# A change to a kernel

A Trainium2 kernel in raw Bass. Each change is traced through the code before it is run; then its result is given, and at the end why.

## The inputs

From the reference program:

~~~python
kernel_name = 'mk_early_fusion_d1_tok_img768_r4_188ae3'
~~~

The reference program's inputs, by name, type and shape:

~~~text
x: float32 [8, 3, 112, 112]
txt: float32 [8, 128, 192]
L0_tok_W: float32 [768, 192]
L0_tok_b: float32 [192]
L0_tok_positions: float32 [1, 192, 14, 14]
L0_tok_cls_embedding: float32 [1, 1, 192]
L0_attn_e: float32 [2, 512, 192]
L0_attn_p: float32 [2, 512, 192]
L0_attn_ln_w: float32 [192]
L0_attn_W_qk: float32 [12, 192]
L0_attn_W_o: float32 [192, 2304]
L0_attn_wte: float32 [50257, 192]
L0_ffn_gate_w: float32 [192, 16]
L0_ffn_gate_b: float32 [16]
L0_ffn_bias: float32 [16]
L0_ffn_Wu: float32 [16, 192, 128]
L0_ffn_bu: float32 [16, 128]
L0_ffn_Wg: float32 [16, 192, 128]
L0_ffn_bg: float32 [16, 128]
L0_ffn_Wd: float32 [16, 128, 192]
L0_ffn_bd: float32 [16, 192]
L0_ffn_sWu: float32 [192, 128]
L0_ffn_sbu: float32 [128]
L0_ffn_sWg: float32 [192, 128]
L0_ffn_sbg: float32 [128]
L0_ffn_sWd: float32 [128, 192]
L0_ffn_sbd: float32 [192]
~~~

## The kernel

This version passes the check below. Parts that the changes do not touch are left out, as marked.

~~~python
import math
from contextlib import ExitStack
import numpy as np
import concourse.bass as bass
from concourse import mybir
F32 = mybir.dt.float32
F32R = mybir.dt.float32r
BF16 = mybir.dt.bfloat16
ALU = mybir.AluOpType
ACT = mybir.ActivationFunctionType
AX = mybir.AxisListType
P = 128
EPS = 1e-5
MASKED = -1e30
NEVER = -3e38
class Tally:
    def __init__(self, sem):
        self.sem, self.base, self.n = sem, 0, 0
    @property
    def at(self):
        return self.base + self.n
    def mark(self, ins):
        ins.then_inc(self.sem, 1)
        self.n += 1
def early_fusion_kernel(nc, x, txt, tok_W, tok_b, tok_pos, tok_cls, ln_w, W_qk, W_o, wte,
                        gate_w, gate_b, bias, experts, bdown, rows, out):
    PAIRS, _, KX, _ = x.shape
    B = 2 * PAIRS
    NTXT, _, E = txt.shape
    NPOS = 49
    NIMG = 1 + NPOS
    S = NIMG + NTXT
    TAIL = S - P
    NH = W_qk.shape[1] // 2
    EB = E - P
    V = wte.shape[0]
    NW, _, WX = experts.shape
    NE = NW - 1
    HID = P
    GRP = 4
    UPB = NH // GRP
    UPP = 2 * UPB
    SP = P + 64
    CW = 2 * S
    TT = 2 * TAIL
    COLS = [(0, P), (CW - P, P), (P, TT)]
    NCH = NH * E // P
    SCALE = float(E) ** -0.5
    WROWS = V // P
    WR = 14
    NCHUNK = WROWS // WR
    WREST = V - P * WROWS
    assert TAIL <= 64 and EB == 64 and WX == 4 * HID + E + 2 and WROWS == WR * NCHUNK and NH == GRP * UPB
    assert PAIRS == 4 and KX == 6 and NPOS <= 64
    NT = 3 * PAIRS
    TG = NE // 2
    TOPK = 4
    ROUTE = 2.5
    KEPT = 8
    WAH0 = 3
    RING = 4
    STEPS = NW
    with ExitStack() as ctx:
        def sb(name, shape, dt=F32):
            return ctx.enter_context(nc.sbuf_tensor(name, shape, dt))
        def sem(name):
            return ctx.enter_context(nc.semaphore(name))
        bank = [ctx.enter_context(nc.psum_tensor(f"bank{n}", [P, 512], F32)) for n in range(8)]
# ... lines 69 to 83 left out
        tokb = sb("tokb", [P, E])
        sizes = (("area_a", 2 * NH * SP), ("area_b", 2 * NH * SP), ("area_o", NCH * CW), ("area_w", 2 * WR * E),
                 ("area_k", KEPT * WX))
        with ExitStack() as plain:
            area_a, area_b, area_o, area_w, area_k = [plain.enter_context(nc.sbuf_tensor(n, [P, c], F32)) for n, c in sizes]
        round_a, round_b, round_o, round_w, round_k = [ctx.enter_context(nc.sbuf_tensor(n + "_r", [P, c], F32R))
                                                       for n, c in sizes]
        def part_of(area, at, *shape):
            n = 1
            for d in shape[1:]:
                n *= d
            names = "abcd"[:len(shape) - 1]
            dims = {c: d for c, d in zip(names, shape[1:])}
            return area[0:shape[0], at:at + n].rearrange(f"p ({' '.join(names)}) -> p {' '.join(names)}", **dims)
        woT = sb("woT", [P, NCH, E])
        w2 = sb("w2", [P, 2, NH])
        w2a, w2b = w2[:, 0], w2[:, 1]
        ROWS = [slice(0, 64), slice(64, P)]
        SIDE = [bank[n][:, 0:2 * P] for n in range(2)]
        SIDE_TAIL = [bank[n][:, 2 * P:2 * P + S] for n in range(2)]
# ... lines 104 to 111 left out
        R = sb("R", [P, NT, E])
# ... lines 113 to 129 left out
        pT1 = sb("pT1", [P, GRP, TAIL])
        oT = part_of(area_o, 0, P, NCH, CW)
        ximg = area_o[:, 0:PAIRS * KX * P].rearrange("p (i k t) -> p i k t", i=PAIRS, k=KX)
        wbar = sb("wbar", [P, 3, E])
        wrest = sb("wrest", [P, E])
        avg = sb("avg", [P, 2])
        cbc = sb("cbc", [P, E])
        xf = hin[:].rearrange("p b c e -> p (b c e)").rearrange("p (i t e) -> p i t e", i=PAIRS, t=3)
        lg = sb("lg", [P, 3, NE])
        mx = sb("mx", [P, 3])
        sc = sb("sc", [P, 3, NE])
        ebase = sb("ebase", [P, 3, NE])
        sel = sb("sel", [P, 3, NE])
        gs = sb("gs", [P, 3, TG])
        top8 = sb("top8", [P, 3, 8])
        above = sb("above", [P, 3, NE])
        tied = sb("tied", [P, 3, NE])
        room = sb("room", [P, 3])
        PAD = 8
        scan = sb("scan", [P, 2, 3, PAD + NE])
        wts = sb("wts", [P, NT, NW])
        emb_bank = [bank[n] for n in (6, 5, 4, 7)]
        in_a = area_a.shape[1] // WX
        def expert_at(e, plain):
            kept, a, b = (area_k, area_a, area_b) if plain else (round_k, round_a, round_b)
            region, n = (kept, e) if e < KEPT else (a, e - KEPT) if e < KEPT + in_a else (b, e - KEPT - in_a)
            return region[:, n * WX:(n + 1) * WX]
        def wx(e):
            return expert_at(e, True)
        wah_early = sb("wah_early", [P, WAH0, 2, HID], F32R)
        wah_late = part_of(round_o, 0, P, NW - WAH0, 2, HID)
        def wah(e):
            return wah_early[:, e] if e < WAH0 else wah_late[:, e - WAH0]
        def wa(e):
            return wx(e)[:, 0:2 * HID].rearrange("p (c k) -> p c k", c=2)
        def wb(e):
            return wx(e)[:, 2 * HID:4 * HID].rearrange("p (c k) -> p c k", c=2)
        def wal(e):
            return expert_at(e, False)[:, 0:2 * HID].rearrange("p (c k) -> p c k", c=2)
        def wbs(e):
            return expert_at(e, False)[:, 2 * HID:4 * HID].rearrange("p (c k) -> p c k", c=2)
        def wdn(e):
            return wx(e)[:, 4 * HID:4 * HID + E]
        def bcol(e, c):
            return wx(e)[:, 4 * HID + E + c:4 * HID + E + c + 1]
        wbt = sb("wbt", [P, 2, 2, HID], F32R)
        at = (NW - KEPT - in_a) * WX
# ... lines 177 to 201 left out
        xnT_psum = sem("xnT_psum")
        xnT_ready = sem("xnT_ready")
        qa_ready = sem("qa_ready")
        qb_ready = sem("qb_ready")
# ... lines 206 to 214 left out
        pv_done = sem("pv_done")
        ot_act = sem("ot_act")
        ot_dve = sem("ot_dve")
        wo_done = sem("wo_done")
        proj_read = sem("proj_read")
        wte_in = [sem("wte_in_even"), sem("wte_in_odd")]
# ... lines 221 to 258 left out
        def _(sp):
            TM = P - NIMG
            def text_in(n, b0, b1):
                sp.dma_start(hin[NIMG:P, b0:b1, 0, :], txt[0:TM, b0:b1, :]).then_inc(s_text[n], 16)
                sp.dma_start(hin[0:TAIL, b0:b1, 1, :], txt[TM:NTXT, b0:b1, :]).then_inc(s_text[n], 16)
# ... lines 264 to 272 left out
            for k in range(2):
                sp.dma_start(htail[TAIL * k:TAIL * k + TAIL, :, :], txt[TM:NTXT, k::2, :]).then_inc(s_text[1], 16)
            sp.dma_start(woT[:], W_o).then_inc(s_wo, 16)
            sp.dma_start(gwa[:], gate_w[0:P, :]).then_inc(s_small2, 16)
            sp.dma_start(gwb[:], gate_w[P:2 * P, :]).then_inc(s_small2, 16)
# ... lines 278 to 281 left out
            for e in range(KEPT):
                sp.dma_start(wx(e), experts[e]).then_inc(w_in[e], 16)
            sp.wait_ge(scores_of[1], UPP * PAIRS)
            for e in range(KEPT, NW):
                sp.dma_start(wx(e), experts[e]).then_inc(w_in[e], 16)
# ... lines 287 to 300 left out
        def _(pool):
# ... lines 302 to 350 left out
            def rstd(n, count):
                pool.wait_ge(var_ready, count)
                pool.tensor_tensor(rs[:, 0:n], ve[:, 0:n], mhalf[:, 0:n], ALU.pow).then_inc(rstd_ready, 1)
            def add_rows(c):
                side = c % 2
                if c >= 2:
                    pool.wait_ge(wte_in[side], 16 * (c // 2))
                    pool.dma_start(wacc[:, side], wte_v[c], accum_op=ALU.add,
                                   max_dma_last_dim=4 * WR * E // 2).then_inc(wte_in[side], 16)
                else:
                    pool.dma_start(wacc[:, side], wte_v[c]).then_inc(wte_in[side], 16)
# ... lines 362 to 380 left out
            def x_low_a(i):
                pool.wait_ge(xfT_act, 4 * i + 2)
                pool.tensor_tensor(xal[:, i % 2], fa, xah[:, i % 2].bitcast(F32), ALU.subtract).then_inc(x_low, 1)
            def x_low_b(i):
                pool.wait_ge(xfT_act, 4 * i + 4)
                pool.tensor_tensor(xbl[:, i % 2], fb, xbh[:, i % 2].bitcast(F32), ALU.subtract).then_inc(x_low, 1)
            def exps_of_gates(i, part, parts):
                if part == 0:
                    pool.wait_ge(nmx_ready, i + 1)
                at = slice(NE // parts * part, NE // parts * (part + 1))
                done = pool.tensor_tensor(sc[:, :, at], ebase[:, :, at], lg[:, :, at], ALU.pow)
                if part == parts - 1:
                    done.then_inc(gexp, 1)
            def w_low(e):
                pool.wait_ge(wh_ready, 2 * e + 1)
                pool.tensor_tensor(wal(e), wa(e), wah(e).bitcast(F32), ALU.subtract).then_inc(wal_ready, 1)
# ... lines 397 to 402 left out
            w_low(2)
            pool.wait_ge(scores_of[1], UPP * PAIRS)
            pool.memset(wT[:], 0.0).then_inc(wT_zero, 1)
            for i in range(PAIRS):
# ... lines 407 to 422 left out
        def _(act):
# ... lines 424 to 428 left out
            def turn_out(b, bt):
                act.wait_ge(xnT_psum, bt + 1)
                act.activation(xa[:, b, :], bank[7][:, 0:SP], ACT.Copy).then_inc(xnT_ready, 1)
                act.activation(xb[0:64, b, :], bank[7][0:64, SP:2 * SP], ACT.Copy)
                act.activation(xb[64:P, b, :], bank[7][0:64, SP:2 * SP], ACT.Copy).then_inc(xnT_ready, 1)
            def exps(u, U):
                sl = u % 2
                for k in range(2):
                    act.wait_ge(max_of[k], U + 1)
                    for j in range(2):
                        n = 2 * k + j
                        act.activation(pm[:, sl, n, :], SIDE[k][:, j * P:(j + 1) * P], ACT.Exp,
                                       bias=nmax[:, sl, n:n + 1], accum_out=psums[:, sl, n:n + 1])
                    act.activation(pt[:, sl, k, :], SIDE_TAIL[k], ACT.Exp, bias=nmax[:, sl, 4 + k:5 + k],
                                   accum_out=psums[:, sl, 4 + k:5 + k]).then_inc(exp_of[k], 1)
            def prob_out(u, U):
                act.wait_ge(turned_main, U + 1)
                at = 0 if u < UPB else TAIL
                act.activation(pT0[:, :, at:at + P], bank[2][:, :].rearrange("p (j t) -> p j t", j=GRP),
                               ACT.Copy).then_inc(probT_main, 1)
            def mix_out(u, U):
                g, b = u % UPB, u // UPB
                act.wait_ge(pv_done, 3 * U + 2)
                act.activation(oT[:, 6 * g:6 * g + 2, b * S:(b + 1) * S],
                               bank[4][:, 0:2 * S].rearrange("p (j t) -> p j t", j=2), ACT.Copy).then_inc(ot_act, 1)
            def queries_b(b, bt, groups):
                for g in groups:
                    for h in range(GRP * g, GRP * g + GRP):
                        side = ROWS[h % GRP // 2]
                        last = act.activation(qb[side, b, :, h, :], xb[side, b, :].rearrange("p (c t) -> p c t", c=3),
                                              ACT.Copy, scale=w2b[side, h:h + 1])
                    last.then_inc(qb_ready, 1)
            turn_out(0, 0)
            act.wait_ge(xnT_ready, 2)
            act.wait_ge(s_w2, 1)
            queries_b(0, 0, [0])
# ... lines 465 to 468 left out
            def features_a(i):
                act.wait_ge(xfT_psum, 2 * i + 1)
                act.activation(fa, bank[7][:, 0:CW], ACT.Copy).then_inc(xfT_act, 1)
                act.activation(xah[:, i % 2], bank[7][:, 0:CW], ACT.Copy).then_inc(xfT_act, 1)
            def features_b(i):
                act.wait_ge(xfT_psum, 2 * i + 2)
                act.activation(fb, bank[7][:, 0:CW], ACT.Copy).then_inc(xfT_act, 1)
                act.activation(xbh[:, i % 2], bank[7][:, 0:CW], ACT.Copy).then_inc(xfT_act, 1)
            def rows_out(i):
                act.wait_ge(wT_psum, i + 1)
                act.wait_ge(wT_zero, 1)
                act.activation(wT[0:NW, i % 2, :], bank[7][0:NW, 0:CW], ACT.Copy).then_inc(wT_ready, 1)
            def w_high(e):
                act.wait_ge(w_in[e], 16)
                act.activation(wah(e), wa(e), ACT.Copy).then_inc(wh_ready, 1)
                if e >= 2:
                    act.wait_ge(wbs_ready, e - 1)
                act.activation(wbt[:, e % 2], wb(e), ACT.Copy, scale=sign[:, 0:1]).then_inc(wh_ready, 1)
            def silu(n, e):
                sl = n % 2
                act.wait_ge(up_ready, n + 1)
                if n >= 2:
                    act.wait_ge(hid_ready, n - 1)
                act.activation(sil[:, sl, :], bank[sl][:, 0:CW], ACT.Silu, bias=bcol(e, 0)).then_inc(silu_ready, 1)
            def pair(i, last):
                U = UPP * i
                for u in range(UPP - 1):
                    exps(u + 1, U + u + 1)
                    if u >= 1:
                        mix_out(u - 1, U + u - 1)
                    prob_out(u, U + u)
                    if i == 0 and u < UPB:
                        act.wait_ge(xnT_ready, 4)
                        queries_b(1, 1, [u])
                    if u == 4 and not last:
                        turn_out(0, 2 * i + 2)
                    if u == 3 and last:
                        w_high(0)
                    if u == 4 and last:
                        features_a(0)
                        w_high(1)
                    if u == 4 and not last:
                        act.wait_ge(xnT_ready, 4 * i + 6)
                        queries_b(0, 2 * i + 2, [0])
                mix_out(4, U + 4)
                prob_out(5, U + 5)
                if last:
                    features_b(0)
                if not last:
                    turn_out(1, 2 * i + 3)
                if not last:
                    exps(0, U + 6)
                mix_out(5, U + 5)
                if not last:
                    act.wait_ge(xnT_ready, 4 * i + 8)
                    queries_b(0, 2 * i + 2, [1, 2])
                    queries_b(1, 2 * i + 3, range(UPB))
            for i in range(PAIRS - 1):
                pair(i, False)
            pair(PAIRS - 1, True)
            w_high(2)
            act.wait_ge(nmx_ready, 1)
            act.activation(sc[:], lg[:], ACT.Exp).then_inc(gexp, 1)
            rows_out(0)
            act.wait_ge(wo_done, 2 * PAIRS)
            for i in range(PAIRS):
                for k in range(STEPS):
                    silu(STEPS * i + k, k)
                    if i == 0 and k + WAH0 < NW:
                        w_high(k + WAH0)
                    if i + 1 < PAIRS:
                        if k == 3:
                            features_a(i + 1)
                        if k == 4:
                            features_b(i + 1)
                        if k == 14:
                            rows_out(i + 1)
            act.wait_ge(out_read, 3 * PAIRS)
            act.dma_start(out[PAIRS - 1, :, 2, :], R[:, 3 * PAIRS - 1, :]).then_inc(last_out, 16)
        @block.tensor
        def _(pe):
            def embed(i):
                pe.wait_ge(s_x[i], 16)
                for k in range(KX):
                    last = pe.matmul(emb_bank[i][:, 0:E], ximg[:, i, k, :], wtok[:, k, :], start=(k == 0), stop=(k == KX - 1))
                last.then_inc(s_embps, 1)
            def keep_awake(count):
                for _ in range(count):
                    pe.matmul(bank[0][:, 0:E], wrest[:, 0:P], wrest[:], start=True, stop=True)
            pe.wait_ge(pool_own, 4)
            keep_awake(6)
# ... lines 560 to 563 left out
            def turn_in(b, bt, i):
                pe.wait_ge(z_ready, 2 * i + b + 1)
                if i == 1:
                    pe.wait_ge(s_hin, PAIRS)
                if not isinstance(bt, int) or bt:
                    pe.wait_ge(xnT_ready, 2 * bt)
                pe.transpose(bank[7][:, 0:P], z[:, b, 0, 0:P], ident[:])
                pe.transpose(bank[7][:, P:SP], z[0:64, b, 1, 0:P], ident[0:64, 0:64])
                pe.transpose(bank[7][0:64, SP:SP + P], z[:, b, 0, P:E], ident[:])
                pe.transpose(bank[7][0:64, SP + P:2 * SP], z[0:64, b, 1, P:E], ident[0:64, 0:64]).then_inc(xnT_psum, 1)
            def scores(u, U):
                g, b = u % UPB, u // UPB
                h = GRP * g
                mains = [m.rearrange("p (j t) -> p j t", j=2) for m in SIDE]
                splits = [m.rearrange("p (j c t) -> p j c t", j=2, c=2) for m in SIDE]
                for k in range(2):
                    at = slice(h + 2 * k, h + 2 * k + 2)
                    if U:
                        pe.wait_ge(exp_of[k], U)
                    pe.matmul(splits[k], xa[:, b, 0:P], qa[:, b, 0:2, at, :].rearrange("p c j t -> p j c t"),
                              start=True, stop=False, skip_group_check=True)
                    pe.matmul(SIDE_TAIL[k], qa[:, b, 2, at, :].rearrange("p j t -> p (j t)"), xa[:, b, 0:S],
                              start=False, stop=False, skip_group_check=True)
                for k in range(2):
                    pe.matmul(mains[k], identb[:], cmask[:].rearrange("p (a t) -> p a t", a=1).broadcast_to([P, 2, P]),
                              start=False, stop=False, skip_group_check=True)
                    pe.matmul(SIDE_TAIL[k][:, P:S], identb[:], tmask[:, 0:TAIL], start=False, stop=False,
                              skip_group_check=True)
                for k in range(2):
                    at, side = slice(h + 2 * k, h + 2 * k + 2), ROWS[k]
                    pe.matmul(splits[k], xb[side, b, 0:P], qb[side, b, 0:2, at, :].rearrange("p c j t -> p j c t"),
                              start=False, stop=True, skip_group_check=True)
                for k in range(2):
                    at, side = slice(h + 2 * k, h + 2 * k + 2), ROWS[k]
                    pe.matmul(SIDE_TAIL[k], qb[side, b, 2, at, :].rearrange("p j t -> p (j t)"), xb[side, b, 0:S],
                              start=False, stop=True, skip_group_check=True).then_inc(scores_of[k], 1)
            def queries_in(bt, g):
                pe.wait_ge(qa_ready, UPB * bt + g + 1)
                pe.wait_ge(qb_ready, UPB * bt + g + 1)
            def turn_probs(u, U):
                sl = u % 2
                pe.wait_ge(prob_main, U + 1)
                for j in range(GRP):
                    last = pe.transpose(bank[2][:, j * P:(j + 1) * P], pm[:, sl, j, :], ident[:])
                last.then_inc(turned_main, 1)
                pe.wait_ge(prob_tail, U + 1)
                for k in range(2):
                    pe.transpose(bank[3][:, k * P:(k + 1) * P], pt[:, sl, k, 0:P], ident[:])
                    last = pe.transpose(bank[3][0:TAIL, (2 + k) * P:(3 + k) * P], pt[:, sl, k, P:S], ident[:])
                last.then_inc(turned_tail, 1)
            def mix(u, U, i):
                b = u // UPB
                tl = slice(P, S) if b == 0 else slice(0, TAIL)
                pe.wait_ge(probT_main, U + 1)
                pe.wait_ge(probT_tail, 2 * U + 2)
                if u == 0:
                    if not isinstance(i, int) or i:
                        pe.wait_ge(proj_read, 3 * i)
                if U == 0:
                    pe.wait_ge(s_hin, 3)
                if u % UPB == 0:
                    pe.wait_ge(xn_ready, 2 * i + b + 1)
                if U:
                    pe.wait_ge(ot_dve, 2 * U - 1)
                halves = [bank[6][64 * jj:64 * jj + 64, 0:2 * S].rearrange("p (q t) -> p q t", q=2) for jj in range(2)]
                for jj, o in enumerate(halves):
                    pe.matmul(o, xn[:, b, 0, P:E], pT0[:, jj:GRP:2, :], start=True, stop=True)
                for jj, o in enumerate(halves):
                    last = pe.matmul(o[:, :, tl], xn[:, b, 1, P:E], pT1[:, jj:GRP:2, :], start=False,
                                     stop=True, skip_group_check=True)
                last.then_inc(pv_done, 1)
                for q in range(2):
                    if U:
                        pe.wait_ge(*((ot_act, U) if q == 0 else (ot_dve, 2 * U)))
                    o = bank[4 + q][:, 0:2 * S].rearrange("p (j t) -> p j t", j=2)
                    pe.matmul(o, xn[:, b, 0, 0:P], pT0[:, 2 * q:2 * q + 2, :], start=True, stop=True)
                    pe.matmul(o[:, :, tl], xn[:, b, 1, 0:P], pT1[:, 2 * q:2 * q + 2, :], start=False,
                              stop=True, skip_group_check=True).then_inc(pv_done, 1)
            def turn_a(i):
                pe.wait_ge(xf_ready, i + 1)
                if i:
                    pe.wait_ge(wT_ready, i)
                for t, (at, n) in enumerate(COLS):
                    last = pe.transpose(bank[7][:, at:at + n], xf[0:n, i, t, 0:P], ident[0:n, 0:n])
                last.then_inc(xfT_psum, 1)
            def turn_b(i):
                pe.wait_ge(xfT_act, 4 * i + 2)
                for t, (at, n) in enumerate(COLS):
                    last = pe.transpose(bank[7][:, at:at + n], xf[0:n, i, t, P:2 * P], ident[0:n, 0:n])
                last.then_inc(xfT_psum, 1)
            def gate(i):
                pe.wait_ge(xfT_act, 4 * i + 4)
                for t, (at, n) in enumerate(COLS):
                    o = bank[7][0:n, t * NE:(t + 1) * NE]
                    pe.matmul(o, fa[:, at:at + n], gwa[:], start=True, stop=False)
                    last = pe.matmul(o, fb[:, at:at + n], gwb[:], start=False, stop=True)
                last.then_inc(gate_psum, 1)
            def turn_rows(i):
                pe.wait_ge(wts_ready, i + 1)
                for t, (at, n) in enumerate(COLS):
                    last = pe.transpose(bank[7][0:NW, at:at + n], wts[0:n, 3 * i + t, :], ident[0:n, 0:n])
                last.then_inc(wT_psum, 1)
            def project(U, last_pair=False):
                pe.wait_ge(ot_act, U + UPP)
                pe.wait_ge(ot_dve, 2 * (U + UPB))
                for t, (at, n) in enumerate(COLS):
                    if t == 1:
                        pe.wait_ge(ot_dve, 2 * (U + UPP))
                    o = bank[4][:, t * E:(t + 1) * E] if t < 2 else bank[5][0:TT, 0:E]
                    for c in range(NCH):
                        last = pe.matmul(o, oT[:, c, at:at + n], woT[:, c, :], start=(c == 0), stop=(c == NCH - 1))
                    if t >= 1:
                        last.then_inc(wo_done, 1)
                    if t == 1 and last_pair:
                        turn_rows(0)
            turn_in(0, 0, 0)
            turn_in(1, 1, 0)
            pe.wait_ge(s_pad, 1)
            queries_in(0, 0)
            scores(0, 0)
            embed(1)
            def mean():
                pe.wait_ge(wsum_ready, 1)
                pe.wait_ge(wte_rest, 16)
                pe.wait_ge(xnT_ready, 2 * B)
                parts = [wacc[:, 0, r, :] for r in range(4)] + [wrest[:]]
                for o, at, m in ((bank[7][:, 0:1], 0, P), (bank[7][0:64, 1:2], P, 64), (bank[7][64:P, 1:2], P, 64)):
                    for k, part in enumerate(parts):
                        last = pe.matmul(o, part[:, at:at + m], vmean[:], start=(k == 0), stop=(k == len(parts) - 1))
                last.then_inc(avg_psum, 1)
            def mean_projected():
                pe.wait_ge(avg_ready, 1)
                pe.wait_ge(wbar_ready, 1)
                for c in range(3):
                    last = pe.matmul(bank[7][:, E:2 * E], avg[:, c // 2:c // 2 + 1].broadcast_to([P, P]), wbar[:, c, :],
                                     start=(c == 0), stop=(c == 2))
                last.then_inc(c_psum, 1)
            def pair(i, last):
                U = UPP * i
                for u in range(UPP - 1):
                    queries_in(2 * i + (u + 1) // UPB, (u + 1) % UPB)
                    scores(u + 1, U + u + 1)
                    if u >= 1:
                        mix(u - 1, U + u - 1, i)
                    if i == 0 and u == 0:
                        embed(2)
                    if i == 0 and u == 1:
                        pe.wait_ge(xnT_ready, 4)
                        embed(3)
                    if u == 1 and last:
                        mean()
                    if u == 2 and last:
                        mean_projected()
                    turn_probs(u, U + u)
                    if u == 4 and last:
                        turn_a(0)
                    if u == 4 and not last:
                        turn_in(0, 2 * i + 2, i + 1)
                mix(4, U + 4, i)
                turn_probs(5, U + 5)
                if last:
                    turn_b(0)
                if not last:
                    turn_in(1, 2 * i + 3, i + 1)
                    queries_in(2 * i + 2, 0)
                    scores(0, U + 6)
                mix(5, U + 5, i)
                if last:
                    pe.wait_ge(s_small2, 80)
                    gate(0)
                    project(U, True)
                else:
                    project(U)
            pe.wait_ge(s_wo, 16)
            for i in range(PAIRS - 1):
                pair(i, False)
            pair(PAIRS - 1, True)
            def products(dst, c, i, e):
                o, p = dst[:, 0:CW], i % 2
                high, low, both = wah(e)[:, c], wal(e)[:, c], wbs(e)[:, c]
                pe.matmul(o, high, xah[:, p], start=True, stop=False)
                pe.matmul(o, high, xal[:, p], start=False, stop=False)
                pe.matmul(o, low, xah[:, p], start=False, stop=False)
                pe.matmul(o, both, xbh[:, p], start=False, stop=False)
                return pe.matmul(o, both, xbl[:, p], start=False, stop=True)
            def up_gate(n):
                sl, i, e = n % 2, n // STEPS, n % STEPS
                if i == 0:
                    pe.wait_ge(wh_ready, 2 * e + 2)
                    pe.wait_ge(wal_ready, e + 1)
                    pe.wait_ge(wbs_ready, e + 1)
                if e == 0:
                    pe.wait_ge(xfT_act, 4 * i + 4)
                    pe.wait_ge(x_low, 2 * i + 2)
# ... lines 758 to 763 left out
            def out_of(t, n):
                return bank[4][:, t * E:(t + 1) * E] if t < 2 else bank[5][0:n, 0:E]
            def down_biases(i):
                pe.wait_ge(wT_ready, i + 1)
                pe.wait_ge(*((out_read, 3 * i) if i else (proj_read, 3 * PAIRS)))
                for t, (at, n) in enumerate(COLS):
                    pe.matmul(out_of(t, n), wT[:, i % 2, at:at + n], bdx[:], start=(t != 1), stop=False, skip_group_check=True)
            def down(n):
                sl, e = n % 2, n % STEPS
                pe.wait_ge(hid_ready, n + 1)
                for t, (at, rows_) in enumerate(COLS):
                    last = pe.matmul(out_of(t, rows_), hidT[:, sl, at:at + rows_], wdn(e), start=False,
                                     stop=(e == STEPS - 1), skip_group_check=True)
                last.then_inc(down_done, 1)
            up_gate(0)
            for i in range(PAIRS):
                for k in range(STEPS):
# ... lines 781 to 783 left out
                    if i + 1 < PAIRS:
# ... lines 785 to 790 left out
                        if k == 13:
                            turn_rows(i + 1)
                    if k == 0:
                        down_biases(i)
                    down(n)
        @block.vector
        def _(dve):
            own = Tally(dve_own)
            def link(ins):
                own.mark(ins)
                dve.wait_ge(dve_own, own.at)
# ... lines 802 to 813 left out
            def embeds_out(i):
                dve.wait_ge(s_embps, i + 1)
                for half in range(2):
                    rows = slice(64 * half, 64 * half + NPOS)
                    last = dve.tensor_tensor(hin[0:NPOS, 2 * i + half, 0, :], emb_bank[i][rows, 0:E], postab[rows, :], ALU.add)
                last.then_inc(s_hin, 1)
            def stats_begin(tiles, add, done=()):
                n = len(tiles)
                for t, src in enumerate(tiles):
                    if t not in done:
                        own.mark(dve.bn_stats(st[0:src.shape[0], t, :], src))
                dve.wait_ge(dve_own, own.at)
                dve.memset(pause[:], 0.0)
                for t, src in enumerate(tiles):
                    own.mark(dve.bn_aggr(mv[0:src.shape[0], t, :], st[0:src.shape[0], t, :]))
                dve.wait_ge(dve_own, own.at)
                dve.tensor_scalar(ve[:, 0:n], mv[:, 0:n, 1], add, None, ALU.add).then_inc(var_ready, 1)
            def norm_begin(h, done=()):
                stats_begin([h[:, 0, 0, :], h[:, 0, 1, :], h[:, 1, 0, :], h[:, 1, 1, :]], EPS * EPS / (1.0 + EPS), done)
            def norm_end(i, h, batches=range(2)):
                dve.wait_ge(rstd_ready, i + 1)
                for b in batches:
                    for t in range(2):
                        own.mark(dve.tensor_scalar(z[:, b, t, :], h[:, b, t, :], mv[:, 2 * b + t, 0:1],
                                                   rs[:, 2 * b + t:2 * b + t + 1], ALU.subtract, ALU.mult))
                    dve.wait_ge(dve_own, own.at)
                    dve.tensor_tensor(z[:, b], z[:, b], lnw[:].rearrange("p (a e) -> p a e", a=1)
                                      .broadcast_to([P, 2, E]), ALU.mult).then_inc(z_ready, 1)
            def keep(b, i):
                dve.wait_ge(z_ready, 2 * i + b + 1)
                dve.tensor_copy(xn[:, b], z[:, b]).then_inc(xn_ready, 1)
            def queries(b, bt, groups=range(UPB)):
                dve.wait_ge(xnT_ready, 2 * bt + 2)
                for g in groups:
                    heads = slice(GRP * g, GRP * g + GRP)
                    keys = xa[:, b, :].rearrange("p (c a t) -> p c a t", c=3, a=1).broadcast_to([P, 3, GRP, 64])
                    scales = w2a[:, heads].rearrange("p (c j t) -> p c j t", c=1, t=1).broadcast_to([P, 3, GRP, 64])
                    dve.tensor_tensor(qa[:, b, :, heads, :], keys, scales, ALU.mult).then_inc(qa_ready, 1)
            def maxima(u, U):
                sl = u % 2
                for k in range(2):
                    dve.wait_ge(scores_of[k], U + 1)
                    dve.tensor_reduce(nmax[:, sl, 2 * k:2 * k + 2], SIDE[k].rearrange("p (j t) -> p j t", j=2), AX.X,
                                      ALU.max, negate=True)
                    dve.tensor_reduce(nmax[:, sl, GRP + k:GRP + k + 1], SIDE_TAIL[k], AX.X, ALU.max,
                                      negate=True).then_inc(max_of[k], 1)
            def divide(u, U):
                sl = u % 2
                for k in range(2):
                    dve.wait_ge(exp_of[k], U + 1)
                link(dve.reciprocal(rsum[:], psums[:, sl, :]))
                dve.tensor_tensor(pm[:, sl], pm[:, sl],
                                  rsum[:, 0:GRP].rearrange("p (j a) -> p j a", a=1).broadcast_to([P, GRP, P]),
                                  ALU.mult).then_inc(prob_main, 1)
                dve.tensor_tensor(pt[:, sl], pt[:, sl],
                                  rsum[:, GRP:GRP + 2].rearrange("p (j a) -> p j a", a=1).broadcast_to([P, 2, S]),
                                  ALU.mult).then_inc(prob_tail, 1)
            def tails_out(u, U):
                at = P if u < UPB else 0
                dve.wait_ge(turned_tail, U + 1)
                dve.tensor_copy(pT0[:, :, at:at + TAIL], bank[3][:, 0:2 * P].rearrange("p (j t) -> p j t", j=GRP)
                                [:, :, 0:TAIL]).then_inc(probT_tail, 1)
                dve.tensor_copy(pT1[0:TAIL, :, :], bank[3][0:TAIL, 2 * P:4 * P].rearrange("p (j t) -> p j t", j=GRP)
                                [:, :, 0:TAIL]).then_inc(probT_tail, 1)
            def mix_out(u, U):
                g, b = u % UPB, u // UPB
                dve.wait_ge(pv_done, 3 * U + 1)
                dve.tensor_copy(oT[:, 6 * g + 2:6 * g + 6:3, b * S:(b + 1) * S],
                                bank[6][:, 0:2 * S].rearrange("p (q t) -> p q t", q=2)).then_inc(ot_dve, 1)
                dve.wait_ge(pv_done, 3 * U + 3)
                dve.tensor_copy(oT[:, 6 * g + 3:6 * g + 5, b * S:(b + 1) * S],
                                bank[5][:, 0:2 * S].rearrange("p (j t) -> p j t", j=2)).then_inc(ot_dve, 1)
            def residual(i):
                for t in range(3):
                    dve.wait_ge(wo_done, 2 * i + (1 if t < 2 else 2))
                    n, m = COLS[t][1], t // 2
                    src = bank[4][:, t * E:(t + 1) * E] if t < 2 else bank[5][0:n, 0:E]
                    old = hin[:, 2 * i + t, 0, :] if t < 2 else htail[0:n, i, :]
                    dve.scalar_tensor_tensor(out=R[0:n, 3 * i + t, :], in0=src, scalar=nreg[0:n, m:m + 1], in1=old,
                                             op0=ALU.mult, op1=ALU.add).then_inc(proj_read, 1)
            def logits(i):
                dve.wait_ge(gate_psum, i + 1)
                own.mark(dve.tensor_tensor(lg[:, 0:2, :], bank[7][:, 0:2 * NE].rearrange("p (t e) -> p t e", t=2),
                                           gbb[:].rearrange("p (a e) -> p a e", a=1).broadcast_to([P, 2, NE]), ALU.add))
                dve.tensor_tensor(lg[0:TT, 2, :], bank[7][0:TT, 2 * NE:3 * NE], gbb[0:TT, :],
                                  ALU.add).then_inc(gate_ready, 1)
            def tiles_of(i):
                return [R[0:COLS[t][1], 3 * i + t, :] for t in range(3)]
            def correct(i):
                dve.wait_ge(proj_read, 3 * (PAIRS if i > 1 else PAIRS - 1))
                tiles = tiles_of(i)
                for t in range(3):
                    n, m = COLS[t][1], t // 2
                    own.mark(dve.scalar_tensor_tensor(out=tiles[t], in0=cbc[0:n, :], scalar=nnreg[0:n, m:m + 1],
                                                      in1=tiles[t], op0=ALU.mult, op1=ALU.add))
                dve.wait_ge(dve_own, own.at)
                stats_begin(tiles, EPS)
            def experts_in(i):
                dve.wait_ge(rstd_ready, PAIRS + i + 1)
                tiles = tiles_of(i)
                for t in range(3):
                    n = COLS[t][1]
                    dve.tensor_scalar(xf[0:n, i, t, 0:E], tiles[t], mv[0:n, t, 0:1], rs[0:n, t:t + 1],
                                      ALU.subtract, ALU.mult)
                    last = dve.tensor_scalar(xf[0:n, i, t, E:2 * P], tiles[t][:, P:E], mv[0:n, t, 0:1],
                                             rs[0:n, t:t + 1], ALU.subtract, ALU.mult)
                last.then_inc(xf_ready, 1)
            def w_stack(e):
                dve.wait_ge(wh_ready, 2 * e + 2)
                dve.scalar_tensor_tensor(out=wbs(e), in0=wb(e), scalar=upper[:, 0:1],
                                         in1=wbt[:, e % 2].bitcast(F32), op0=ALU.mult, op1=ALU.add).then_inc(wbs_ready, 1)
            def weigh(n):
                m = n - n // STEPS - 1
                dve.wait_ge(silu_ready, n + 1)
                dve.wait_ge(wbc_in[m % RING], 16 * (m // RING + 1))
                dve.tensor_tensor(sil[:, n % 2, :], sil[:, n % 2, :], wbc[:, m % RING, :], ALU.mult).then_inc(weighted, 1)
            def fuse(n):
                sl, e = n % 2, n % STEPS
                dve.wait_ge(gt_ready, n + 1)
                if e:
                    dve.wait_ge(weighted, n - n // STEPS)
                else:
                    dve.wait_ge(silu_ready, n + 1)
                if n >= 2:
                    dve.wait_ge(down_done, n - 1)
                dve.scalar_tensor_tensor(out=hidT[:, sl, :], in0=bank[2 + sl][:, 0:CW], scalar=bcol(e, 1),
                                         in1=sil[:, sl, :], op0=ALU.add, op1=ALU.mult).then_inc(hid_ready, 1)
            def finish(i):
                dve.wait_ge(down_done, STEPS * (i + 1))
                for t in range(3):
                    n = COLS[t][1]
                    src = bank[4][:, t * E:(t + 1) * E] if t < 2 else bank[5][0:n, 0:E]
                    dve.tensor_tensor(R[0:n, 3 * i + t, :], src, R[0:n, 3 * i + t, :], ALU.add).then_inc(out_read, 1)
            dve.wait_ge(s_text[0], 48)
            for t in (1, 3):
# ... lines 949 to 965 left out
            def rows(v, n):
                return v.rearrange("p (t a) -> p t a", a=1).broadcast_to([P, 3, n])
            def softmax_start(i):
                dve.wait_ge(gate_ready, i + 1)
                dve.wait_ge(dve_own, own.at)
                link(dve.tensor_reduce(mx[:], lg[:], AX.X, ALU.max))
                dve.tensor_tensor(lg[:], lg[:], rows(mx[:], NE), ALU.subtract).then_inc(nmx_ready, 1)
            def softmax_end(i):
                dve.wait_ge(gexp, i + 1)
                link(dve.tensor_reduce(mx[:], sc[:], AX.X, ALU.add))
                link(dve.reciprocal(mx[:], mx[:]))
                link(dve.tensor_tensor(sc[:], sc[:], rows(mx[:], NE), ALU.mult))
                link(dve.tensor_tensor(sel[:], sc[:],
                                       rbias[:].rearrange("p (a e) -> p a e", a=1).broadcast_to([P, 3, NE]), ALU.add))
                link(dve.tensor_reduce(gs[:], sel[:].rearrange("p t (g a) -> p t g a", a=2), AX.X, ALU.add))
            def first_four(v, n):
                a, c = above[:, :, 0:n], tied[:, :, 0:n]
                for t in range(3):
                    own.mark(dve.max(out=top8[:, t, :], in_=v[:, t, 0:n]))
                dve.wait_ge(dve_own, own.at)
                fourth = top8[:, :, TOPK - 1:TOPK].broadcast_to([P, 3, n])
# ... lines 987 to 1000 left out
                link(dve.tensor_tensor(a, a, c, ALU.add))
            def choose_groups():
                first_four(gs, TG)
                pairs = above[:, :, 0:TG].rearrange("p t (g a) -> p t g a", a=1).broadcast_to([P, 3, TG, 2])
                link(dve.tensor_tensor(sel[:].rearrange("p t (g a) -> p t g a", a=2),
                                       sel[:].rearrange("p t (g a) -> p t g a", a=2), pairs, ALU.mult))
                link(dve.tensor_scalar(gs[:], above[:, :, 0:TG], -1.0, -NEVER, ALU.add, ALU.mult))
                pairs = gs[:].rearrange("p t (g a) -> p t g a", a=1).broadcast_to([P, 3, TG, 2])
                link(dve.tensor_tensor(sel[:].rearrange("p t (g a) -> p t g a", a=2),
                                       sel[:].rearrange("p t (g a) -> p t g a", a=2), pairs, ALU.add))
            def choose_experts(i):
                first_four(sel, NE)
                dve.scalar_tensor_tensor(out=wts[:, 3 * i:3 * i + 3, 0:NE], in0=above[:], scalar=ROUTE, in1=sc[:], op0=ALU.mult,
                                         op1=ALU.mult).then_inc(wts_ready, 1)
            def pair(i, last, norms, sums=False):
                U = UPP * i
                for u in range(UPP - 1):
                    divide(u, U + u)
                    maxima(u + 1, U + u + 1)
                    if u >= 1:
                        mix_out(u - 1, U + u - 1)
                    if i == 0 and u < 2:
                        embeds_out(2 + u)
                    tails_out(u, U + u)
                    if u == 4 and not last:
                        queries(0, 2 * i + 2, [0])
                    if i == 0 and u < UPB:
                        queries(1, 1, [u])
                    if i == 0 and u == 0:
                        dve.wait_ge(s_text[1], 64)
                        dve.wait_ge(s_hin, 2)
                        norm_begin(hin[:, 2:4])
                    if sums:
                        if u < 3:
                            link(dve.tensor_tensor(wbar[:], woT[:, 0:3, :] if u == 0 else wbar[:],
                                                   woT[:, 3 * u + 3:3 * u + 6, :], ALU.add))
                        else:
                            done = dve.tensor_tensor(wbar[:], wbar[:], woT[:, 3 * u + 3:3 * u + 6, :], ALU.add)
                            if u == 3:
                                link(done)
                            else:
                                done.then_inc(wbar_ready, 1)
                    if last:
# ... lines 1044 to 1060 left out
                    if not last:
                        at = u - (2 if i == 0 else 1)
                        if at in (0, 1):
                            norm_end(i + 1, hin[:, 2 * i + 2:2 * i + 4], [at])
                divide(5, U + 5)
                mix_out(4, U + 4)
                if not last:
                    keep(0, i + 1)
                tails_out(5, U + 5)
                if not last:
                    maxima(0, U + 6)
                mix_out(5, U + 5)
                if not last:
                    queries(0, 2 * i + 2, [1, 2])
                    keep(1, i + 1)
                    queries(1, 2 * i + 3)
                    if norms:
                        norm_begin(hin[:, 2 * i + 4:2 * i + 6])
                else:
                    w_stack(0)
                    w_stack(1)
                    logits(0)
                    softmax_start(0)
                    w_stack(2)
                    softmax_end(0)
                    choose_groups()
                    choose_experts(0)
                residual(i)
            for i in range(PAIRS - 1):
                pair(i, False, i + 2 < PAIRS, i + 2 == PAIRS)
            pair(PAIRS - 1, True, False)
            for i in range(PAIRS):
                for k in range(STEPS):
                    n = STEPS * i + k
                    if k:
                        weigh(n)
                    fuse(n)
                    if i == 0 and k + WAH0 < NW:
                        w_stack(k + WAH0)
                    if k == 0 and i:
                        finish(i - 1)
                    if i + 1 < PAIRS:
                        if k == 1:
                            experts_in(i + 1)
                        if k == 5:
                            logits(i + 1)
                            softmax_start(i + 1)
                        if k == 10:
                            softmax_end(i + 1)
                        if k == 11:
                            choose_groups()
                        if k == 12:
                            choose_experts(i + 1)
                        if k == 14 and i + 2 < PAIRS:
                            correct(i + 2)
            finish(PAIRS - 1)
_INS = ['x', 'txt', 'L0_tok_W', 'L0_tok_b', 'L0_tok_positions', 'L0_tok_cls_embedding', 'L0_attn_ln_w', 'L0_attn_W_qk',
        'L0_attn_W_o', 'L0_attn_wte', 'L0_ffn_gate_w', 'L0_ffn_gate_b', 'L0_ffn_bias', 'experts', 'bdown']
_OUTS = [((4, 128, 3, 192), 'float32')]
def _patches(x):
    b, c, h, w = x.shape
    g = h // 16
    t = x.reshape(b, c, g, 16, g, 16).transpose(0, 2, 4, 1, 3, 5).reshape(b // 2, 2, g * g, c * 2, P)
    out = np.zeros((b // 2, P, c * 2, 2, 64), x.dtype)
    out[..., 0:g * g] = t.transpose(0, 4, 3, 1, 2)
    return out.reshape(b // 2, P, c * 2, P)
def _positions(pos):
    e, h = pos.shape[1:3]
    t = pos[0, :, 0::2, 0::2].reshape(e, -1).T
    out = np.zeros((2, 64, e), pos.dtype)
    out[:, 0:t.shape[0]] = t
    return out.reshape(P, e)
def _head_scales(w):
    out = np.zeros((P, 2, w.shape[0]), w.dtype)
    out[:, 0] = w[:, 0:P].T
    out[0:64, 1] = out[64:P, 1] = w[:, P:].T
    return out.reshape(P, -1)
def _head_rows(w):
    e = w.shape[0]
    t = w.T.reshape(-1, 2, e, e)
    low = t[:, :, P:].reshape(-1, 1, P, e)
    return np.concatenate([t[:, :, 0:P], low], axis=1).reshape(-1, P, e).transpose(1, 0, 2)
_LAID = {'x': _patches, 'txt': lambda t: t.transpose(1, 0, 2), 'L0_tok_W': lambda w: w.reshape(-1, P, w.shape[1]).transpose(1, 0, 2),
         'L0_tok_positions': _positions, 'L0_attn_W_qk': _head_scales, 'L0_attn_W_o': _head_rows}
def _experts(Wu, bu, Wg, bg, Wd, sWu, sbu, sWg, sbg, sWd):
    up, gt, dn = [np.concatenate([s[None], w]) for s, w in ((sWu, Wu), (sWg, Wg), (sWd, Wd))]
    b1, b2 = [np.concatenate([s[None], w])[:, :, None] for s, w in ((sbu, bu), (sbg, bg))]
    low = np.concatenate([up[:, P:], gt[:, P:]], axis=2)
    return np.concatenate([up[:, 0:P], gt[:, 0:P], np.concatenate([low, low], axis=1), dn, b1, b2], axis=2)
def _tokens(r):
    out = np.zeros((8, 178, 192), r.dtype)
    for b in range(8):
        i, k = b // 2, b % 2
        out[b, 1:50], out[b, 0] = r[i, 0:49, k], r[i, 49, k]
        out[b, 50:P], out[b, P:] = r[i, 50:P, k], r[i, 50 * k:50 * k + 50, 2]
    return out
def kernel(**inputs):
    import numpy as _np
    import concourse.bacc as _bacc
    from concourse import mybir as _mybir
    from concourse.bass_utils import run_bass_kernel_spmd as _run
    nc = _bacc.Bacc("TRN2", target_bir_lowering=False, num_devices=1)
    arrays, args = {}, []
    given = {name: _np.asarray(a) for name, a in inputs.items()}
# ... lines 1165 to 1169 left out
    for name in _INS:
        a = _np.ascontiguousarray(_LAID[name](given[name]) if name in _LAID else given[name])
        arrays[f"in_{name}_dram"] = a
        args.append(nc.dram_tensor(f"in_{name}_dram", a.shape, _mybir.dt.from_np(a.dtype), kind="ExternalInput").ap())
    args.append(nc.dram_tensor("gate_rows", [4, 16, 356], _mybir.dt.float32).ap())
    for i, (shape, dtype) in enumerate(_OUTS):
        dt = _mybir.dt.from_np(_np.dtype(dtype))
        args.append(nc.dram_tensor(f"out_{i}_dram", shape, dt, kind="ExternalOutput").ap())
# ... lines 1178 to 1181 left out
~~~

## The check

Each version is built for the chip and then run in the instruction-level simulator with its race detector on. The run must end, and the outputs must be finite and agree with the reference within bounds. A version can fail by a data race, a semaphore race, a deadlock, NaN or inf, wrong values, a read of memory that it has not written, or a refusal by the build. The simulator fills memory that was never written with NaN and refuses most reads of bytes that still belong to an earlier tile.

## Change 1, to the kernel above

~~~diff
--- before.py
+++ after.py
@@ -150,6 +150,10 @@
         wts = sb("wts", [P, NT, NW])
         emb_bank = [bank[n] for n in (6, 5, 4, 7)]
         in_a = area_a.shape[1] // WX
+        def projected(i, t):
+            if t == 2:
+                return bank[5][0:TT, 0:E]
+            return bank[7][:, 0:E] if t == 0 and i < PAIRS - 1 else bank[4][:, t * E:(t + 1) * E]
         def expert_at(e, plain):
             kept, a, b = (area_k, area_a, area_b) if plain else (round_k, round_a, round_b)
             region, n = (kept, e) if e < KEPT else (a, e - KEPT) if e < KEPT + in_a else (b, e - KEPT - in_a)
@@ -530,7 +534,7 @@
             act.wait_ge(nmx_ready, 1)
             act.activation(sc[:], lg[:], ACT.Exp).then_inc(gexp, 1)
             rows_out(0)
-            act.wait_ge(wo_done, 2 * PAIRS)
+            act.wait_ge(wo_done, 3 * PAIRS)
             for i in range(PAIRS):
                 for k in range(STEPS):
                     silu(STEPS * i + k, k)
@@ -663,19 +667,22 @@
                 for t, (at, n) in enumerate(COLS):
                     last = pe.transpose(bank[7][0:NW, at:at + n], wts[0:n, 3 * i + t, :], ident[0:n, 0:n])
                 last.then_inc(wT_psum, 1)
-            def project(U, last_pair=False):
-                pe.wait_ge(ot_act, U + UPP)
-                pe.wait_ge(ot_dve, 2 * (U + UPB))
-                for t, (at, n) in enumerate(COLS):
-                    if t == 1:
-                        pe.wait_ge(ot_dve, 2 * (U + UPP))
-                    o = bank[4][:, t * E:(t + 1) * E] if t < 2 else bank[5][0:TT, 0:E]
-                    for c in range(NCH):
-                        last = pe.matmul(o, oT[:, c, at:at + n], woT[:, c, :], start=(c == 0), stop=(c == NCH - 1))
-                    if t >= 1:
-                        last.then_inc(wo_done, 1)
-                    if t == 1 and last_pair:
-                        turn_rows(0)
+            def project(i, t):
+                at, n = COLS[t]
+                if t == 0:
+                    pe.wait_ge(ot_act, UPP * i + UPB)
+                    pe.wait_ge(ot_dve, 2 * (UPP * i + UPB))
+                    if i == PAIRS - 1:
+                        pe.wait_ge(ot_act, UPP * PAIRS)
+                    else:
+                        pe.wait_ge(xnT_ready, 4 * i + 8)
+                if t == 1:
+                    pe.wait_ge(ot_act, UPP * (i + 1))
+                    pe.wait_ge(ot_dve, 2 * UPP * (i + 1))
+                o = projected(i, t)
+                for c in range(NCH):
+                    last = pe.matmul(o, oT[:, c, at:at + n], woT[:, c, :], start=(c == 0), stop=(c == NCH - 1))
+                last.then_inc(wo_done, 1)
             turn_in(0, 0, 0)
             turn_in(1, 1, 0)
             pe.wait_ge(s_pad, 1)
@@ -703,6 +710,8 @@
                 for u in range(UPP - 1):
                     queries_in(2 * i + (u + 1) // UPB, (u + 1) % UPB)
                     scores(u + 1, U + u + 1)
+                    if u == 0 and i:
+                        project(i - 1, 2)
                     if u >= 1:
                         mix(u - 1, U + u - 1, i)
                     if i == 0 and u == 0:
@@ -731,9 +740,11 @@
                 if last:
                     pe.wait_ge(s_small2, 80)
                     gate(0)
-                    project(U, True)
-                else:
-                    project(U)
+                project(i, 0)
+                project(i, 1)
+                if last:
+                    turn_rows(0)
+                    project(i, 2)
             pe.wait_ge(s_wo, 16)
             for i in range(PAIRS - 1):
                 pair(i, False)
@@ -883,11 +894,11 @@
                 dve.wait_ge(pv_done, 3 * U + 3)
                 dve.tensor_copy(oT[:, 6 * g + 3:6 * g + 5, b * S:(b + 1) * S],
                                 bank[5][:, 0:2 * S].rearrange("p (j t) -> p j t", j=2)).then_inc(ot_dve, 1)
-            def residual(i):
-                for t in range(3):
-                    dve.wait_ge(wo_done, 2 * i + (1 if t < 2 else 2))
+            def residual(i, tiles):
+                for t in tiles:
+                    dve.wait_ge(wo_done, 3 * i + t + 1)
                     n, m = COLS[t][1], t // 2
-                    src = bank[4][:, t * E:(t + 1) * E] if t < 2 else bank[5][0:n, 0:E]
+                    src = projected(i, t)
                     old = hin[:, 2 * i + t, 0, :] if t < 2 else htail[0:n, i, :]
                     dve.scalar_tensor_tensor(out=R[0:n, 3 * i + t, :], in0=src, scalar=nreg[0:n, m:m + 1], in1=old,
                                              op0=ALU.mult, op1=ALU.add).then_inc(proj_read, 1)
@@ -1019,6 +1030,8 @@
                     maxima(u + 1, U + u + 1)
                     if u >= 1:
                         mix_out(u - 1, U + u - 1)
+                    if u == 0 and i:
+                        residual(i - 1, [2])
                     if i == 0 and u < 2:
                         embeds_out(2 + u)
                     tails_out(u, U + u)
@@ -1085,7 +1098,7 @@
                     softmax_end(0)
                     choose_groups()
                     choose_experts(0)
-                residual(i)
+                residual(i, range(3) if last else range(2))
             for i in range(PAIRS - 1):
                 pair(i, False, i + 2 < PAIRS, i + 2 == PAIRS)
             pair(PAIRS - 1, True, False)
~~~

### Trace

1. The hunks, in order.
- New `projected(i, t)`: tile 2 in `bank[5][0:TT, 0:E]`, tile 0 of pairs 0 to 2 in `bank[7][:, 0:E]`, the rest in `bank[4]`.
- ScalarE's wait on `wo_done` goes from 8 to 12.
- `project` becomes per tile, with new waits on `ot_act`, `ot_dve`, `xnT_ready`; every tile increments `wo_done`.
- PE `pair`: `project(i - 1, 2)` after `scores(1, U + 1)`.
- End of PE `pair`: tiles 0 and 1, then for the last pair `turn_rows(0)` and tile 2.
- `residual(i, tiles)` waits `wo_done >= 3 * i + t + 1`.
- DVE `pair`: `residual(i - 1, [2])` at u = 0.
- End of DVE `pair`: two tiles, three for the last pair.

2. Constants. PAIRS = 4; `mix(5, U + 5, i)` gives UPP = 6, UPB = 3. S = 178, TAIL = 50, CW = 356, TT = 100, E = 192. `COLS` = (0,128), (228,128), (128,100).

3. Do the counts agree? PE order: (0,0), (0,1), (0,2) inside pair 1, (1,0), and so on to (3,2). Tile (i, t) is increment 3i+t+1, which is what `residual` waits for; the total is 12, matching ScalarE's `3 * PAIRS`. DVE issues `residual` in the same tile order, so `proj_read` reaches 3i after tile (i-1, 2) and 12 at the end. `correct` waits 9 or 12; its early calls in the last pair are in lines left out.

4. Are the `oT` reads covered? Tile 0 reads columns 0:128, batch 0, units U to U+2: `ot_act >= 6i+3`, `ot_dve >= 2(6i+3)`. Pair 0: 3 and 6. Tile 1 reads columns 228:356 and tile 2 columns 128:228, both batches: `ot_act >= 6(i+1)`, `ot_dve >= 12(i+1)`, waited at t == 1, ahead of tile 2 in PE's stream. All written.

5. Can the next pair overwrite `oT` under the delayed tile 2? Both `mix_out(0, U)` wait on `pv_done` 3U+1 or 3U+2, incremented by matmuls of `mix(0, U, i)`, issued after `project(i - 1, 2)`. The Trainium skill, "TensorE: Matmul & The Clock Gate", states that matmuls start and end in program order. `mix` also has `pe.wait_ge(proj_read, 3 * i)`, which follows the wait on `wo_done`. Closed by that line.

6. Banks 4 and 5. Tile 1 writes `bank[4][:, 192:384]` after `ot_act >= 6(i+1)`, ScalarE's last read of the bank. Its DVE read comes before `mix(0)` through `proj_read >= 3i`. For pair 3, tile 0 waits `ot_act >= 24`, and DVE's `residual(3, ...)` comes after `choose_experts(0)`. Here DVE may now read `bank[4][:, 0:192]` once `wo_done >= 10`, while tile 1 writes the same bank: is that ordered? Before it, `choose_experts(0)` runs on DVE, but nothing in that chain waits for `project(3, 1)`: `gate(0)` precedes `project(3, 0)` on PE, and `logits`, `softmax_start`, `softmax_end` depend on `gate_psum`, `gate_ready`, `nmx_ready`, `gexp` and `dve_own`. `w_stack(0..2)` wait on `wh_ready`, whose producers wait on `w_in` and `wbs_ready`. The old code waited `2 * i + 1` = 7, incremented after tile 1. Now `residual` tile 0 waits 10 (after tile 0 only) and reads bank 4, all 128 partitions, while tile 1's 18 matmuls write columns 192:384 of it. `turn_rows(0)` waits for `wts_ready`, but it comes after tile 1 and orders nothing for DVE. The Trainium skill, "PSUM — Partial Sum Buffer", states that a TensorE write and a VectorE read on one bank and quadrant collide even at disjoint columns. No semaphore separates the two; the long DVE chain only makes the overlap unlikely in time.

7. Bank 5 for the delayed tile. The write follows `ot_dve >= 12(i+1)`, DVE's last copy out of bank 5. The next write is `mix(0)`, behind `proj_read >= 3i`. `embed(2)` uses bank 4 and `embed(1)` bank 5 in pair 0 only, where no delayed tile runs. Ordered.

8. Deadlock from the delayed tile? In pair 1, PE issues `scores(1, 7)`, then `project(0, 2)` without waits. DVE runs `divide(0, 6)`, `maxima(1, 7)`, `residual(0, [2])` waiting `wo_done >= 3`, then `tails_out(0, 6)`. `queries_in(2, 1)` needs `qa_ready >= 8`, given at the end of DVE's pair 0. `residual(0, range(2))` needs only `wo_done` 1 and 2. `xnT_ready >= 8` for i = 0 comes from `turn_out(1, 3)`, fed by `turn_in(1, 3, 1)` earlier on PE. No cycle forms.

9. Bank 7, write of tile 0. The earlier contents are read by `turn_out(1, 2i+3)`, which brings `xnT_ready` to 2(2i+3)+2 = 4i+8: 8, 12, 16. The second increment sits on the last of its three activations, and the wait is `pe.wait_ge(xnT_ready, 4 * i + 8)`. The middle activation has no increment of its own, as at `turn_in`'s wait on `2 * bt`; it stands ahead of the incrementing one in ScalarE's FIFO queue. For pair 0, `embed(3)` wrote bank 7 at u = 1 and `embeds_out(3)` read it; `turn_in` with i == 1 waits `s_hin >= PAIRS` earlier on PE. Covered.

10. Bank 7, the read and the next writer. `residual(i, ...)` tile 0 reads `bank[7][:, 0:192]` after `wo_done >= 3i+1`. For i = 0, 1 the next write is `turn_in(0, 2i+4, i+2)` at u = 4 of pair i+1, after `mix(0)` and its `proj_read` wait. For i = 2 it is `mean()` at u == 1 of pair 3, placed after `mix(0, 18, 3)`, which waits `proj_read >= 9`. Even earlier, `queries_in` does not cover it, but no bank 7 write stands there. ScalarE's next reads of bank 7 follow `xnT_psum` or `xfT_psum`. The group starts with `start=(c == 0)`, so stale bits do not matter. For pairs 0 to 2 tiles 0 and 1 thus sit in different banks.

11. Removed waits. The old `ot_act >= U + UPP` before tile 0 protected bank 4; it is kept where bank 4 is still the target. `turn_rows(0)` keeps its place between tiles 1 and 2. All new operands are fp32 PSUM slices of 192 columns, legal for PE writes and DVE reads; no SBUF is added.

12. Weighing. Counts, `oT`, banks 5 and 7 close on quoted waits, and no deadlock appears. One ordering was lost: in pair 3, DVE's read of `bank[4][:, 0:192]` waits for `wo_done >= 10`, while `project(3, 1)` writes `bank[4][:, 192:384]` until 11. The bytes are disjoint, so this is a bank conflict, not an overlap, and in time DVE's routing chain probably finishes after tile 1, which starts directly behind tile 0. The Trainium skill does not say whether the race detector judges banks by ordering or by time; lines left out in `first_four` and DVE's `pair` are not relied on. On the printed lines the two accesses to bank 4 are unordered, and the forecast is a PSUM bank race there, with a pass as the alternative.

Verdict before the run: it fails with a data race (chance of passing: 36 in 100).

### Result

The version failed with a data race.

~~~text
PsumBankConflict: PSUM bank conflict (core 0): DVE READ(bank4) and the earlier PE WRITE(bank4) both use PSUM bank 4, partitions 0-31, and nothing orders them: the earlier instruction is PE instruction #972 and engine DVE is only synchronized with PE instructions through #956.
Prior Instruction I-2480 :  PE Matmult out=[dt.float32@bank4_set+192:[[512, 128], [1, 192]]] in=[dt.float32@woT_set+2880:[[3456, 128], [1, 192]], dt.float32@area_o_set+5568:[[6408, 128], [1, 128]]] start_tensor_calc=False stop_tensor_calc=False tile_size=(128, 128) tile_position=(0, 0) 
Current Instruction I-4512 : DVE TensorScalarPtr wait:S[wo_done]>=10 out=[dt.float32@R_set+1728:[[2304, 128], [1, 192]]] in=[dt.float32@bank4_set:[[512, 128], [1, 192]], dt.float32@nreg_set:[[2, 128], [1, 1]], dt.float32@hin_set+2304:[[3072, 128], [1, 192]]] op0=AluOpType.mult reverse0=False op1=AluOpType.add reverse1=False apply_transpose=False is_tensor_scalar_addr=False is_scalar_tensor_tensor=True is_tensor_tensor_scan=False negate_second_output=False  update:S[proj_read]++1
~~~

## Trying a fix

Step 6 found it: DVE I-4512 waits `wo_done` >= 10 and reads `bank4`; PE I-2480 (#972) writes `bank4` column 192 with `woT` chunk 15 and `oT` column 228, tile 1. Coverage ends at #956. Tile 0 of pair 3 must wait for 11.

~~~diff
--- before.py
+++ after.py
@@ -897,5 +897,5 @@
             def residual(i, tiles):
                 for t in tiles:
-                    dve.wait_ge(wo_done, 3 * i + t + 1)
+                    dve.wait_ge(wo_done, 3 * i + (2 if t == 0 and i == PAIRS - 1 else t + 1))
                     n, m = COLS[t][1], t // 2
                     src = projected(i, t)
~~~

For pair 3, tile 0 now waits for 11, the increment on the last matmul of `project(3, 1)`, so both PE writes to `bank4` precede both DVE reads. PE reaches that increment without waiting on `residual(3, ...)`, so no cycle forms. Pairs 0 to 2 keep tile 0 in bank 7 and their old counts. The remaining risk is a second fault hidden by the first, for instance a wait on `wo_done` in a left-out line; the printed waits agree, so a pass is likely. Chance of passing: 90 in 100.

The patched version passed the check.

The run confirms that waiting for 11 removes the conflict and that nothing hidden behind it showed; the patched version was not run on a chip. The patch cures the fault. It gives up only the overlap of tile 0's read with tile 1's matmuls in pair 3. Moving that tile to bank 7 in `projected` would be another place, but that bank is also used by `gate(0)` and `logits(0)` before it and by `turn_rows(0)` after it. Tile 0 would have to wait for the reads of `logits(0)`, and `turn_rows(0)` for DVE's read of tile 0. It was not tried.

## Why change 1 failed

The deciding rule comes from the Trainium skill, "PSUM — Partial Sum Buffer": two engines on one bank and quadrant collide even at disjoint columns. The checker objects because no semaphore orders the pair.

Before the change `wo_done` rose only for `t >= 1`, so in pair 3 the wait `2 * i + 1` = 7 already stood behind tile 1's last matmul. By that page, an overlap on a chip raises `PSUM_COLLISION` and mostly gives the reader wrong data (not run).

The trace in hindsight. Step 6 decided the case, and its argument about the missing order holds. Steps 6 and 12 also guessed at timing ("unlikely in time", "probably finishes after tile 1"), and the message speaks against those guesses. The message names c = 15 of 18 as the earlier write, so in the simulated order the read likely fell inside tile 1's group.

Step 12's doubt about how the detector judges is settled by the message's "nothing orders them": the missing order is the fault. The patched version alters only that wait and passes, so the checker found nothing in banks 5 and 7 or `oT`, in line with steps 4, 5, 7, 9 and 10. Step 3 left the early `correct` calls to left-out lines.

To carry over. When a semaphore is changed to count per tile and a reader's wait is moved earlier, check for every trip, the last included, whether another engine's access to the same PSUM bank and quadrant, such as the next matmul group's write, is still ordered against the read. Disjoint columns do not separate the accesses of two engines.
